# A change to a kernel

A Trainium2 kernel in raw Bass for eight cores. Each change is traced through the code before it is run; then its result is given, and at the end why.

## The inputs

From the reference program:

~~~python
kernel_name = 'mk_hybrid_d2_jaxref_r8_0025a0'
~~~

The reference program's inputs, by name, type and shape, before any split over the cores:

~~~text
L0_attn_a_x: float32 [4, 512, 128]
L0_attn_a_Wq: float32 [128, 128]
L0_attn_a_bq: float32 [128]
L0_attn_a_Wk: float32 [128, 128]
L0_attn_a_bk: float32 [128]
L0_attn_a_Wv: float32 [128, 128]
L0_attn_a_bv: float32 [128]
L0_attn_a_Wo: float32 [128, 128]
L0_attn_a_bo: float32 [128]
L0_attn_b_w_cq: float32 [128, 96]
L0_attn_b_g_qnorm: float32 [96]
L0_attn_b_w_dq_nope: float32 [96, 512]
L0_attn_b_w_dq_rope: float32 [96, 1024]
L0_attn_b_w_ckv: float32 [128, 32]
L0_attn_b_g_kvnorm: float32 [32]
L0_attn_b_w_dk_nope: float32 [32, 512]
L0_attn_b_w_dv: float32 [32, 512]
L0_attn_b_w_krope: float32 [128, 64]
L0_attn_b_w_imp: float32 [128, 1]
L0_attn_b_w_selk: float32 [128, 1536]
L0_attn_b_w_selv: float32 [128, 512]
L0_attn_b_w_wink: float32 [128, 1536]
L0_attn_b_w_winv: float32 [128, 512]
L0_attn_b_w_gate: float32 [128, 3]
L0_attn_b_w_proj: float32 [512, 128]
L0_ffn_n1_w: float32 [128]
L0_ffn_n2_w: float32 [128]
L0_ffn_wq: float32 [128, 128]
L0_ffn_wk: float32 [128, 128]
L0_ffn_wv: float32 [128, 128]
L0_ffn_wo: float32 [128, 128]
L0_ffn_qn_w: float32 [8]
L0_ffn_kn_w: float32 [8]
L0_ffn_gate_w: float32 [4, 128]
L0_ffn_e0_up: float32 [256, 128]
L0_ffn_e0_down: float32 [128, 256]
L0_ffn_e1_w1: float32 [256, 128]
L0_ffn_e1_w2: float32 [256, 128]
L0_ffn_e1_down: float32 [128, 256]
L0_ffn_e2_l1: float32 [256, 128]
L0_ffn_e2_l2: float32 [256, 256]
L0_ffn_e2_l3: float32 [256, 256]
L0_ffn_e2_l4: float32 [128, 256]
L0_ffn_e3_down: float32 [128, 128]
L0_ffn_e3_up: float32 [256, 128]
L0_ffn_e3_out: float32 [128, 256]
L1_attn_a_Wq: float32 [128, 128]
L1_attn_a_bq: float32 [128]
L1_attn_a_Wk: float32 [128, 128]
L1_attn_a_bk: float32 [128]
L1_attn_a_Wv: float32 [128, 128]
L1_attn_a_bv: float32 [128]
L1_attn_a_Wbeta: float32 [128, 128]
L1_attn_a_bbeta: float32 [128]
L1_attn_a_Walpha: float32 [128, 128]
L1_attn_a_balpha: float32 [128]
L1_attn_b_w_qkv: float32 [128, 3072]
L1_attn_b_w_gates: float32 [128, 16]
L1_attn_b_w_out: float32 [1024, 128]
L1_ffn_weight: float32 [128, 128]
L1_ffn_bias: float32 [128]
~~~

## The kernel

This version passes the check below. Parts that the changes do not touch are left out, as marked.

~~~python
from contextlib import ExitStack
import numpy as np
from concourse import mybir
F32 = mybir.dt.float32
BF16 = mybir.dt.bfloat16
ALU = mybir.AluOpType
ACT = mybir.ActivationFunctionType
AX = mybir.AxisListType
P = 128
BATCH, SEQ, D = 4, 512, 128
CORES = 8
NT = SEQ // P
# ... lines 13 to 37 left out
    at, out = 0, {}
    for name, rows, cols in table:
# ... lines 40 to 82 left out
def linear_attention(nc, m, x, weights, tables):
# ... lines 84 to 87 left out
    with ExitStack() as ctx:
# ... lines 89 to 92 left out
        with nc.Block() as block:
# ... lines 94 to 104 left out
            def _(pe):
# ... lines 106 to 118 left out
                for t in range(NT):
                    pe.matmul(m.ps[1 + t][:, 0:384], m.YT[:, t * P:(t + 1) * P], m.w["a_wqkv"],
                              start=False, stop=True, skip_group_check=True).then_inc(s["proj"], 1)
                def turn(g):
                    for k, pad in enumerate((m.Kp, m.Qp)):
# ... lines 124 to 130 left out
                        mm.then_inc(s["turned"], 1)
                def scores(g):
                    pe.wait_ge(s["laid"], 2 * g + 2)
                    if g:
                        pe.wait_ge(s["masked"], 4 * g)
# ... lines 136 to 140 left out
                    mm.then_inc(s["scores"], 1)
# ... lines 142 to 151 left out
                def values(g):
# ... lines 153 to 159 left out
                    pe.wait_ge(s["masked"], 4 * g + 4)
# ... lines 161 to 165 left out
                    mm.then_inc(s["numden"], 1)
# ... lines 167 to 171 left out
                for g in range(NG):
# ... lines 173 to 177 left out
                    if g + 2 == NG:
                        pe.wait_ge(s["laid"], 2 * NG)
                        for t in range(NT):
                            pe.matmul(m.ps[7][:, t * P:(t + 1) * P], m.ones[0:1, 0:P],
                                      m.w["a_brow"][:, 384:512], start=(t == 0), stop=False,
                                      skip_group_check=True)
# ... lines 184 to 187 left out
            def _(act):
# ... lines 189 to 199 left out
                def lay(g):
                    act.wait_ge(s["turned"], 2 * g + 1)
                    act.copy(keys_of(g), m.ps[6][:]).then_inc(s["laid"], 1)
                    act.wait_ge(s["turned"], 2 * g + 2)
# ... lines 204 to 211 left out
            def _(dve):
# ... lines 213 to 235 left out
                def masks(g):
                    if g >= 2:
                        dve.wait_ge(s["numden"], g - 1)
# ... lines 239 to 243 left out
                    dve.wait_ge(s["scores"], g + 1)
                    for j in range(4):
                        dve.tensor_tensor(weights_of(g, j).rearrange("p (c i) -> p c i", c=NT),
                                          m.ps[j][:].rearrange("p (c i) -> p c i", c=NT),
                                          m.t["upto"].unsqueeze(1).to_broadcast([P, NT, P]),
                                          ALU.mult).then_inc(s["masked"], 1)
# ... lines 250 to 269 left out
                pool.tensor_copy(m.identb[:], m.t["ident"])
# ... lines 271 to 282 left out
def take_numden(act, m, s, g):
    act.wait_ge(s["numden"], g + 1)
    act.copy(m.Aall[:, g, :], m.ps[5][:]).then_inc(s["numden_out"], 1)
def invert(dve, m, s, g, eps=0.0):
    dve.wait_ge(s["numden_out"], g + 1)
    if g:
        dve.wait_ge(s["normed"], g)
    dve.transpose(m.R[:], m.Aall[:, g, :]).then_inc(s["den_turned"], 1)
    dve.wait_ge(s["den_turned"], g + 1)
    dens, small = m.R[:].rearrange("p (n r) -> p n r", r=32)[:, :, 8], m.g16b[:]
    if eps:
        dve.tensor_scalar(small, dens, eps, None, ALU.add).then_inc(s["den_eps"], 1)
        dve.wait_ge(s["den_eps"], g + 1)
        dens = small
    dve.reciprocal(small, dens).then_inc(s["rden"], 1)
def widen(engine, m, s, g):
    engine.wait_ge(s["rden"], g + 1)
    engine.tensor_copy(m.A[:].rearrange("p (n r) -> p n r", r=32), m.g16b[:].unsqueeze(2).to_broadcast([P, 16, 32])
                       ).then_inc(s["rden_wide"], 1)
def turn_back(dve, m, s, g):
    dve.wait_ge(s["rden_wide"], g + 1)
    dve.transpose(m.R[:], m.A[:]).then_inc(s["spread"], 1)
def scale_nums(engine, m, s, g):
    engine.wait_ge(s["spread"], g + 1)
    engine.tensor_tensor(m.Aall[:, g, :], m.Aall[:, g, :], m.R[:], ALU.mult).then_inc(s["normed"], 1)
# ... lines 308 to 314 left out
def project(pe, m, s, bank, weights, started=False):
    for g in range(NG):
        pe.wait_ge(s["normed"], g + 1)
# ... lines 318 to 326 left out
HEAD_COLS = 1280
def unit_cols(u):
    return sum(WIDTH[kt] for kt, _ in UNITS[u])
def score_max(pe, m, q, k, before, done, tiles=range(NT), places=range(NT), bank_of=lambda m, place: m.ps[place % 2]):
    for place in places:
        before(place)
        i = tiles[place]
        bank = bank_of(m, place)
        pe.matmul(bank[:, 0:(i + 1) * P], q[:, i * P:(i + 1) * P], k[:, 0:(i + 1) * P],
                  start=True, stop=False, skip_group_check=True)
        pe.matmul(bank[:, i * P:(i + 1) * P], m.identb[:], m.mask_qk[:], start=False, stop=True,
                  skip_group_check=True).then_inc(done, 1)
def score_unit(pe, m, q, k, u, bank, done):
    for n, (kt, at) in enumerate(UNITS[u]):
        pe.matmul(bank[:, at:at + WIDTH[kt]], k[:, kt * P:(kt + 1) * P], q[:, kt * P:SEQ],
                  start=(n == 0), stop=False, skip_group_check=True)
        mm = pe.matmul(bank[:, at:at + P], m.identb[:], m.mask_kq[:], start=False, stop=True,
                       skip_group_check=True)
# ... lines 345 to 347 left out
def rms_scalar_sum(act, m, s, after=None):
# ... lines 349 to 356 left out
def rms_vector(dve, m, s):
# ... lines 358 to 360 left out
    dve.reciprocal(m.rstd[:], m.std[:]).then_inc(s["sq_rstd"], 1)
# ... lines 362 to 365 left out
def rms_tensor(pe, m, s, bank):
    for t in range(NT):
        pe.wait_ge(s["h_ready"], t + 1)
        pe.transpose(m.ps[bank][:, t * P:(t + 1) * P], m.H[:, t, :], m.ident).then_inc(s["h_turned"], 1)
# ... lines 370 to 390 left out
TURNS = head_turns()
# ... lines 392 to 398 left out
def maxima_at(n):
    early = {-1: [0, 1, 2], 0: [3], 1: [4, 5]}
    return early[n] if n in early else [n + LOOK_AHEAD] if n + LOOK_AHEAD < 16 else []
def ffn_attention(nc, m):
# ... lines 403 to 410 left out
    probs = m.big[:].rearrange("p (n c) -> p n c", c=HEAD_COLS)
# ... lines 412 to 415 left out
    with ExitStack() as ctx:
# ... lines 417 to 420 left out
        with nc.Block() as block:
# ... lines 422 to 441 left out
            def _(pe):
# ... lines 443 to 448 left out
                def turn(i):
                    what, pair, _ = TURNS[i]
# ... lines 451 to 460 left out
                    mm.then_inc(s["turned"], 1)
# ... lines 462 to 475 left out
                def second(n, units):
                    wait_laid(pe, s, TURN_AT["max", n // 2])
                    for u in units:
                        if 3 * n + u >= 2:
                            pe.wait_ge(s["probs"], 3 * n + u - 1)
                        score_unit(pe, m, queries[:, n // 2, :], keys[:, n, :], u, m.ps[2 + (3 * n + u) % 2], s["scores"])
                def values(g, tiles):
                    if g:
                        pe.wait_ge(s["numden_out"], g)
                    for kt in tiles:
                        pe.wait_ge(s["probs"], 12 * g + 10 + [kt in [i for i, _ in unit] for unit in UNITS].index(True))
# ... lines 487 to 490 left out
                    if NT - 1 in tiles:
                        mm.then_inc(s["numden"], 1)
# ... lines 493 to 521 left out
            def _(act):
# ... lines 523 to 526 left out
                for half in range(2):
# ... lines 528 to 534 left out
                    act.wait_ge(s["head_mean"], half + 1)
                    act.activation(m.hstd[:, r], m.hmean[:, r], ACT.Sqrt).then_inc(s["head_std"], 1)
                warm(act, m, ACT.Exp)
                def lay(i):
                    what, pair, _ = TURNS[i]
                    act.wait_ge(s["turned"], i + 1)
# ... lines 541 to 569 left out
                for n in range(16):
                    for u in range(3):
                        act.wait_ge(s["scores"], 3 * n + u + 1)
                        act.activation(probs[:, n % 6, UNIT_AT[u]:UNIT_AT[u] + unit_cols(u)],
                                       m.ps[2 + (3 * n + u) % 2][:, 0:unit_cols(u)], ACT.Exp, scale=scale
                                       ).then_inc(s["probs"], 1)
# ... lines 576 to 585 left out
            def _(dve):
# ... lines 587 to 597 left out
                dve.reciprocal(roots, roots).then_inc(s["ln_rstd"], 1)
# ... lines 599 to 603 left out
                def head_sums(half):
# ... lines 605 to 609 left out
                    dve.wait_ge(s["head_sum"], 2 * half + 2)
                    dve.tensor_scalar(m.hmean[:, r], flat(m.hsum)[:, r], 0.125, FFN_EPS, ALU.mult, ALU.add
                                      ).then_inc(s["head_mean"], 1)
                def norm_heads(half):
                    r = slice(64 * half, 64 * half + 64)
                    dve.wait_ge(s["head_std"], half + 1)
                    dve.reciprocal(flat(m.hsum)[:, r], m.hstd[:, r]).then_inc(s["head_rstd"], 1)
                    dve.wait_ge(s["head_rstd"], half + 1)
                    for t in (2 * half, 2 * half + 1):
                        dve.wait_ge(s["vcopy"], t + 1)
                        dve.tensor_tensor(qk[:, :, t, :, :],
                                          m.ps[1 + t][:, 0:256].rearrange("p (n j d) -> p n j d", j=2, d=8),
                                          m.hsum[:, t, :].rearrange("p (n j) -> p n j", j=2).unsqueeze(3)
                                          .to_broadcast([P, 16, 2, 8]), ALU.mult).then_inc(s["normed_qk"], 1)
# ... lines 624 to 630 left out
                def split(n, part):
# ... lines 632 to 637 left out
                    dve.tensor_copy(hi_q, q.unsqueeze(2).to_broadcast([P, rows, 3, 8])).then_inc(s["hi_q"], 1)
# ... lines 639 to 667 left out
                for n in range(16):
# ... lines 669 to 672 left out
                    for i, (what, pair, after) in enumerate(TURNS):
                        if after == n and LAID[i] != "laid":
                            dve.wait_ge(s["turned"], i + 1)
# ... lines 676 to 707 left out
def experts(nc, m, quantize_weight):
    with ExitStack() as ctx:
        s, used = sems(nc, ctx, "moe", RMS_SEMS + "gate_sum logits gmax gshift gexp gsum grec probs gt "
                       "eq eqlow rank_terms rank kept topsum topeps toprec weights hidden_sum hidden gated out_sum "
                       "mixed residual chain weight_ready weight_turned weight_laid")
        with nc.Block() as block:
# ... lines 714 to 717 left out
            def _(pe):
# ... lines 719 to 723 left out
                for n, (name, sources, w, at, func) in enumerate(HIDDEN):
# ... lines 725 to 738 left out
                    while outs and outs[0][0] == n:
# ... lines 740 to 747 left out
                        for t in range(NT):
# ... lines 749 to 751 left out
                            mm = pe.matmul(m.ps[6 + done % 2][:, r], m.hid[:, TILE[b], r],
                                           m.w[w][:, P:256], start=False, stop=True,
                                           skip_group_check=True)
                        mm.then_inc(s["out_sum"], 1)
                        done += 1
                if quantize_weight:
                    pe.wait_ge(s["weight_ready"], 1)
                    pe.wait_ge(s["hidden"], len(HIDDEN))
                    pe.transpose(m.ps[0][:, 0:P], m.PT[:, 0, P:2 * P], m.ident).then_inc(s["weight_turned"], 1)
# ... lines 761 to 779 left out
            def _(dve):
# ... lines 781 to 794 left out
                dve.reciprocal(m.g4b[:], m.g4[:]).then_inc(s["grec"], 1)
                dve.wait_ge(s["grec"], 1)
                dve.tensor_tensor(te(m.g16), te(m.g16b), over(m.g4b[:]), ALU.mult
                                  ).then_inc(s["probs"], 1)
                dve.wait_ge(s["probs"], 1)
# ... lines 800 to 822 left out
                dve.reciprocal(m.g4b[:], m.g4[:]).then_inc(s["toprec"], 1)
# ... lines 824 to 888 left out
for at, item in enumerate(maxima(0)):
# ... lines 890 to 906 left out
def latent_attention(nc, m, mw):
    scale = 96 ** -0.5
    X = m.banks[:, 0:4, :]
    with ExitStack() as ctx:
# ... lines 911 to 950 left out
        with nc.Block() as block:
# ... lines 952 to 982 left out
            def _(pe):
# ... lines 984 to 986 left out
                def put(item):
# ... lines 988 to 1010 left out
                    elif kind == "before":
# ... lines 1012 to 1014 left out
                        for t in range(1, NT):
                            mm = pe.matmul(bank[:, t:4], m.ones[:], m.small[:, 20:24 - t], start=False, stop=True,
                                           skip_group_check=True)
# ... lines 1018 to 1028 left out
                    elif kind == "max":
# ... lines 1030 to 1039 left out
                        cols = (i + 1) * P
# ... lines 1041 to 1044 left out
                        mm = pe.matmul(tiles[:, :, i * P:cols], m.identb[:],
                                       m.mask_qk[:].unsqueeze(1).to_broadcast([P, len(heads), P]), start=False, stop=True,
                                       skip_group_check=True)
# ... lines 1048 to 1069 left out
                def scores(n, u, parts):
                    g, x = QUADS[n]
                    if 0 in parts:
                        if 3 * n + u:
                            pe.wait_ge(s["probs"], exps_count(n, u) - 2)
# ... lines 1075 to 1089 left out
                    if 3 in parts:
                        mm.then_inc(s["scores"], 1)
                def values(n, u, tiles, last):
# ... lines 1093 to 1097 left out
                    if n and u == 0:
                        pe.wait_ge(s["num_out"], n)
                        pe.wait_ge(s["den_out"], n)
                    v = m.V1 if x == LATENT else m.VW
                    for kt in tiles:
                        at = dict(UNITS[u])[kt]
                        for bank in (4, 5) if n == LAST else (4,):
                            for j in range(4):
                                mm = pe.matmul(m.ps[bank][32 * j:32 * j + 32, kt * P:SEQ],
                                               v[:, kt, 4 * g + j, :] if bank == 4 else m.ones[:, 0:32],
                                               m.probs[u][:, j, at:at + WIDTH[kt]], start=(kt == 0), stop=(kt == 2),
                                               skip_group_check=True)
                    if last:
                        mm.then_inc(s["read"], 1)
                def denominators(n):
                    pe.wait_ge(s["summed"], 3 * n + 3)
                    for j in range(4):
                        mm = pe.matmul(m.ps[5][32 * j:32 * j + 32, P:SEQ], m.ones[:, 0:32], m.den_sum[:, j, P:SEQ],
                                       start=True, stop=True, skip_group_check=True)
                    mm.then_inc(s["read"], 1)
# ... lines 1118 to 1122 left out
                def latents():
# ... lines 1124 to 1142 left out
                    mm.then_inc(s["turned"], 1)
# ... lines 1144 to 1184 left out
                pe.wait_ge(s["probs"], exps_count(n, 2))
                for g in range(NG):
                    pe.wait_ge(s["normed"], min(2 * g + 2, n))
# ... lines 1188 to 1193 left out
                for t in range(NT):
                    mm = pe.matmul(m.ps[0][:, t * P:(t + 1) * P], m.nums[n % 2][:, t * P:(t + 1) * P],
                                   m.w["m_proj"][:, 3 * P:4 * P], start=False, stop=True,
                                   skip_group_check=True)
                mm.then_inc(s["out_sum"], 1)
            @block.scalar
            def _(act):
# ... lines 1201 to 1253 left out
                def exponentials(n, u):
                    act.wait_ge(s["scores"], scores_count(n, u))
# ... lines 1256 to 1258 left out
                    cols = unit_cols(u)
                    for j in (0, 2):
                        act.activation(m.probs[u][:, j:j + 2, 0:cols], X[:, j:j + 2, 0:cols], ACT.Exp, scale=scale
                                       ).then_inc(s["probs"], 1)
                def take_num(n):
                    act.wait_ge(s["read"], 3 * n + 3)
                    if n >= 2:
                        act.wait_ge(s["normed"], n - 1)
                    act.copy(m.nums[n % 2], m.ps[4]).then_inc(s["num_out"], 1)
# ... lines 1268 to 1282 left out
                act.wait_ge(s["turned"], 1)
                act.activation(m.NCT, m.ps[7][:], ACT.Copy, scale=m.w["m_gqkv"]).then_inc(s["laid"], 1)
                warm(act, m, ACT.Exp)
                for item in OPENING:
                    if not by_vector(item):
                        if item == ("v1", 0):
                            act.wait_ge(s["gates"], 1)
# ... lines 1290 to 1322 left out
            def _(dve):
                def take(item):
                    kind, bank = item[0], ring(item)
                    wait_filled(dve, item)
                    if kind in ("q", "win"):
# ... lines 1328 to 1332 left out
                        done = dve.tensor_tensor(m.R2[part], bank, m.t["rope_s"], ALU.mult)
# ... lines 1334 to 1363 left out
                    elif kind == "vs":
                        done = dve.scalar_tensor_tensor(
# ... lines 1366 to 1384 left out
                def invert(n):
                    dve.wait_ge(s["read"], 3 * n + 3)
                    if n:
                        dve.wait_ge(s["spread"], n)
                    dve.transpose(m.turned, m.ps[5]).then_inc(s["den_out"], 1)
                    dve.wait_ge(s["den_out"], n + 1)
                    dens = m.turned.rearrange("p (n r) -> p n r", r=32)[:, :, 0]
                    dve.reciprocal(m.g16b[:], dens).then_inc(s["rden"], 1)
                def turn_back(n):
                    dve.wait_ge(s["rden"], n + 1)
                    dve.tensor_copy(m.turned.rearrange("p (n r) -> p n r", r=32),
                                    m.g16b[:].unsqueeze(2).to_broadcast([P, 16, 32])).then_inc(s["rden_wide"], 1)
                    dve.wait_ge(s["rden_wide"], n + 1)
                    if n >= 2:
                        dve.wait_ge(s["normed"], n - 1)
                    dve.transpose(m.dens[n % 2], m.turned).then_inc(s["spread"], 1)
                def scale_picked(g):
# ... lines 1402 to 1405 left out
                    dve.reciprocal(m.g64b[:, 0:16], sums).then_inc(s["picked_rden"], 1)
# ... lines 1407 to 1413 left out
                def squares():
                    dve.wait_ge(s["latent"], NT)
                    dve.tensor_copy(m.R[:, 0:2 * P], m.ps[3][:, 0:2 * P]).then_inc(s["copied"], 1)
# ... lines 1417 to 1428 left out
                def rope_key(half, to, table):
                    dve.wait_ge(s["krope"], half + 1)
                    dve.scalar_tensor_tensor(to, m.ps[(0, 4)[half]], 1.0 / 16, m.t[table], ALU.mult, ALU.mult
                                             ).then_inc(s["rope_parts"], 1)
                def norm_latents():
                    dve.wait_ge(s["roots"], 1)
                    dve.reciprocal(m.small[:, 56:64], m.small[:, 40:48]).then_inc(s["rroots"], 1)
# ... lines 1436 to 1440 left out
                def spread_key(half):
                    r = slice(32 * half, 32 * half + 32)
                    dve.wait_ge(s["k_ready"], half + 1)
# ... lines 1444 to 1456 left out
                def scale_gates():
# ... lines 1458 to 1460 left out
                    dve.tensor_scalar(m.gates[:], m.small[:, 52:55], m.small[:, 16:17], None, ALU.mult
                                      ).then_inc(s["gates"], 1)
# ... lines 1463 to 1539 left out
                dve.wait_ge(s["num_out"], n + 1)
                dve.wait_ge(s["spread"], n + 1)
                dve.tensor_tensor(m.nums[n % 2], m.nums[n % 2], m.dens[n % 2], ALU.mult).then_inc(s["last"], 1)
# ... lines 1543 to 1545 left out
            def _(pool):
# ... lines 1547 to 1553 left out
                def cut(n, u):
                    pool.wait_ge(s["probs"], exps_count(n, u))
# ... lines 1556 to 1559 left out
                def add(n, u):
                    pool.wait_ge(s["cut"], cuts_count(n, u))
                    for kt, at in UNITS[u]:
# ... lines 1563 to 1569 left out
                        else:
                            pool.wait_ge(s["summed"], 3 * n + (1, 0, 2, 1)[kt])
                        pool.tensor_tensor(to, before, m.probs[u][:, :, at:at + WIDTH[kt]], ALU.add).then_inc(s["summed"], 1)
                def norm(n):
                    g, x = QUADS[n]
                    num, den = m.nums[n % 2], m.dens[n % 2]
                    pool.wait_ge(s["spread"], n + 1)
                    pool.wait_ge(s["num_out"], n + 1)
                    if x == LATENT:
                        pool.tensor_tensor(m.Aall[:, g, :], num, den, ALU.mult).then_inc(s["normed"], 1)
                    else:
                        pool.tensor_tensor(num, num, den, ALU.mult).then_inc(s["part"], 1)
                        pool.wait_ge(s["part"], g + 1)
                        pool.tensor_tensor(m.Aall[:, g, :], m.Aall[:, g, :], num, ALU.add).then_inc(s["normed"], 1)
                def join(g):
                    pool.wait_ge(s["normed"], 2 * g + 1 if g else 2)
# ... lines 1586 to 1589 left out
                pool.tensor_tensor(m.KR[0], m.KR[0], m.Q[:, 4, :], ALU.subtract).then_inc(s["k_ready"], 1)
                pool.wait_ge(s["rope_parts"], 4)
                pool.tensor_tensor(m.KR[1], m.KR[1], m.Q[:, 3, :], ALU.add).then_inc(s["k_ready"], 1)
# ... lines 1593 to 1612 left out
def gated_attention(nc, m):
# ... lines 1614 to 1623 left out
    with ExitStack() as ctx:
# ... lines 1625 to 1627 left out
        with nc.Block() as block:
# ... lines 1629 to 1632 left out
            def _(pe):
# ... lines 1634 to 1642 left out
                for h in range(2):
# ... lines 1644 to 1647 left out
                    mm.then_inc(s["scores"], 1)
# ... lines 1649 to 1708 left out
            def _(dve):
# ... lines 1710 to 1772 left out
                for h in range(2):
                    dve.wait_ge(s["decay"], NT * (h + 1))
                    dve.wait_ge(s["scores"], h + 1)
# ... lines 1776 to 1790 left out
HALVES = 2
# ... lines 1792 to 1821 left out
def quantized_linear(nc, m, sw=None, out_row=None):
    x, tiles = (m.X, NT) if out_row is None else (m.XS, QT)
    cols, half = tiles * P, tiles * P // HALVES
    with ExitStack() as ctx:
        s, used = sems(nc, ctx, "fp6", LN_SEMS + "weights chain ready turned laid out_sum residual")
        with nc.Block() as block:
# ... lines 1828 to 1838 left out
            def _(dve):
                ln_vector(dve, m, s, x, tiles)
                dve.wait_ge(s["ln_y"], tiles)
                quantize(dve, s["chain"], s["ready"], flat(m.Y)[:, 0:cols], m.H.rearrange("p t d -> p (t d)")[:, 0:cols],
                         [m.PT[:, n, :] for n in range(4)], m.small, cols, HALVES)
                for h in range(HALVES):
                    dve.wait_ge(s["out_sum"], h + 1)
                    r = slice(h * half, (h + 1) * half)
                    dve.tensor_tensor(flat(x)[:, r], flat(x)[:, r], m.ps[1 + 2 * h][:, 0:half], ALU.add
                                      ).then_inc(s["residual"], 1)
            @block.tensor
            def _(pe):
                for h in range(HALVES):
                    for t in range(tiles // HALVES):
                        pe.matmul(m.ps[1 + 2 * h][:, t * P:(t + 1) * P], m.ones[0:1, 0:P], m.w["q_brow"],
                                  start=(t == 0), stop=False, skip_group_check=True)
                for h in range(HALVES):
                    pe.wait_ge(s["ready"], h + 1)
                    for t in range(tiles // HALVES):
                        mm = pe.transpose(m.ps[2 * h][:, t * P:(t + 1) * P], m.H[:, tiles // HALVES * h + t, :], m.ident)
                    mm.then_inc(s["turned"], 1)
                for h in range(HALVES):
                    pe.wait_ge(s["laid"], h + 1)
                    for t in range(tiles // HALVES):
                        mm = pe.matmul(m.ps[1 + 2 * h][:, t * P:(t + 1) * P], m.YT[:, h * half + t * P:h * half + (t + 1) * P],
                                       m.WQT[:], start=False, stop=True, skip_group_check=True)
                    mm.then_inc(s["out_sum"], 1)
            @block.scalar
            def _(act):
                ln_scalar(act, m, s, tiles)
                for h in range(HALVES):
                    act.wait_ge(s["turned"], h + 1)
                    act.copy(m.YT[:, h * half:(h + 1) * half], m.ps[2 * h][:, 0:half]).then_inc(s["laid"], 1)
        retire(m, ctx, used)
SOFTCAP = 50.0
QT = 2
OWN_TILES = [(0, 3), (1, 2)]
HEAD_P = 768
HP_AT = [0, 256, 512, 640]
HP_WIDTH = [256, 256, 128, 128]
CAP_UNITS = [[0, 1], [2, 3]]
CAP_BANKS = [[2, 3], [6, 7]]
PAIRS = 8
S_COLS = PAIRS * 3 * P + 4 * P + P
def own_rows_of(dve, pick, out, x, s, done):
    dve.tensor_scalar(out[:], x[:, 0:NT:3, :], pick[:, 0:1], None, ALU.mult).then_inc(s[done], 1)
    dve.wait_ge(s[done], 1)
    dve.scalar_tensor_tensor(out[:], x[:, 1:3, :], pick[:, 1:2], out[:], ALU.mult, ALU.add
                             ).then_inc(s[done], 1)
def capped_attention(nc, m):
    b = Named()
    b.w = m.hid[:, 0:6, :].rearrange("p n c -> p (n c)").rearrange("p (g c) -> p g c", g=PAIRS)
    b.q = [m.B1[:, n, :] for n in range(2)]
    b.k = [m.PT[:, n, :] for n in range(2)]
# ... lines 1893 to 1905 stand in the diff
            def _(sp):
                clear_stale(sp, m)
            @block.gpsimd
# ... lines 1909 to 1915 stand in the diff
                ln_tensor(pe, m, s, 2)
                pe.wait_ge(s["picks"], 2)
                pe.wait_ge(s["own_y"], 2)
                for t in range(QT):
                    mm = pe.transpose(m.ps[3][:, t * P:(t + 1) * P], m.YS[:, t, :], m.ident)
                mm.then_inc(s["own_turned"], 1)
                keep_warm(pe, m, m.ps[7], 2)
                def project_qk(g):
                    if g:
                        pe.wait_ge(s["v_laid"], g)
                    pe.matmul(m.ps[0][:, 0:256], b.w[:, g, 0:P], b.yst, start=True, stop=True)
                    if g:
                        pe.wait_ge(s["qk_laid"], 2 * g)
                    pe.matmul(m.ps[1][:], b.w[:, g, P:2 * P], m.YT[:], start=True, stop=True
# ... lines 1930 to 1936 left out
                def scores(g):
                    pe.wait_ge(s["qk_laid"], 2 * g + 2)
                    for u, tiles in enumerate(CAP_UNITS):
                        if g:
                            pe.wait_ge(s["tanhs"], 4 * g - 2 + 2 * u)
                        for kt in tiles:
                            at = HP_AT[kt] - HP_AT[tiles[0]]
                            for j in range(2):
                                r = slice(64 * j, 64 * j + 64)
                                mm = pe.matmul(m.ps[CAP_BANKS[u][j]][:, at:at + HP_WIDTH[kt]],
                                               b.k[g % 2][r, kt * P:(kt + 1) * P],
                                               b.q[g % 2][r, 256 - HP_WIDTH[kt]:256], start=True, stop=True)
                        mm.then_inc(s["scores"], 1)
                def values(g):
                    pe.wait_ge(s["masked"], 4 * g + 4)
                    pe.wait_ge(s["v_laid"], g + 1)
                    if g:
# ... lines 1954 to 1970 stand in the diff
                          ).then_inc(s["gate_sum"], 1)
                project_qk(0)
                project_v(0)
                pe.wait_ge(s["gates"], 1)
                scores(0)
                project_qk(1)
                project_v(1)
                for g in range(PAIRS):
                    if g + 1 < PAIRS:
                        scores(g + 1)
# ... lines 1981 to 1994 stand in the diff
                ln_scalar(act, m, s)
                ln_copy(act, m, s, 2)
                act.wait_ge(s["own_turned"], 1)
                act.copy(b.yst, m.ps[3][:, 0:256]).then_inc(s["own_yt"], 1)
# ... lines 1999 to 2019 stand in the diff
                take_num(PAIRS - 1)
            @block.vector
            def _(dve):
                ln_vector(dve, m, s)
                dve.wait_ge(s["ln_y"], NT)
                own_rows_of(dve, m.t["pick"], m.YS, m.Y, s, "own_y")
                own_rows_of(dve, m.t["pick"], m.XS, m.X, s, "own_x")
                def lay_qk(g):
                    dve.wait_ge(s["qk"], g + 1)
                    if g >= 2:
                        dve.wait_ge(s["scores"], 2 * g - 2)
                    dve.tensor_copy(b.q[g % 2], m.ps[0][:, 0:256]).then_inc(s["qk_laid"], 1)
                    dve.tensor_copy(b.k[g % 2], m.ps[1][:]).then_inc(s["qk_laid"], 1)
# ... lines 2033 to 2044 stand in the diff
                                      ).then_inc(s["masked"], 1)
                    last = p[:, HP_AT[3]:HP_AT[3] + P]
                    dve.tensor_tensor(last, last, mask[:, 3 * P:4 * P], ALU.mult).then_inc(s["masked"], 1)
                lay_qk(0)
# ... lines 2049 to 2080 stand in the diff
        retire(m, ctx, used)
def ffn(nc, m, quantize_weight=False):
    ffn_attention(nc, m)
    experts(nc, m, quantize_weight)
def batch_row(nc, m, out_row, x, weights, tables, m_weights, s_weights):
    linear_attention(nc, m, x, weights, tables)
    ffn(nc, m, quantize_weight=True)
    latent_attention(nc, m, m_weights)
    ffn(nc, m)
    gated_attention(nc, m)
    quantized_linear(nc, m, sw=s_weights)
    capped_attention(nc, m)
    quantized_linear(nc, m, out_row=out_row)
    m.stale.close()
def more_memory(sb, m, b12):
# ... lines 2096 to 2099 left out
    wide = sb("probs", [P, 3, 3, SEQ])
    m.probs_wide = wide
    cols = wide[:].rearrange("p h u c -> p (h u c)")
    m.S = cols[:, 0:768].rearrange("p (g c n) -> p g c n", g=2, c=3)
# ... lines 2104 to 2114 left out
    spread = m.Kp[:].rearrange("p t h d -> p (t h d)").bitcast(BF16).rearrange("p (j n) -> p j n", n=SEQ)
    m.KWB = sb("KWB", [P, 4, SEQ], BF16)
    m.stage, m.latent_stage = [spread[:, 0:3, :], spread[:, 3:6, :]], spread[:, 6, :]
    m.KR = [m.Q[:, 6, :], m.Q[:, 7, :]]
# ... lines 2119 to 2125 left out
    m.turned = big[:, spare + 512 * 6:spare + 512 * 7]
    m.probs = [cols[:, 0:2048].rearrange("p (j c) -> p j c", j=4), cols[:, 2048:4096].rearrange("p (j c) -> p j c", j=4),
# ... lines 2128 to 2130 left out
    m.nums, m.dens = ([own[:], big[:, spare + 512 * n:spare + 512 * n + 512]] for n, own in ((4, m.A), (5, m.R)))
# ... lines 2132 to 2134 left out
    m.small, m.own, m.gates = sb("small", [P, 64]), sb("own", [P, 20]), sb("gates", [P, 3])
    m.XS, m.YS = (m.hid[:, n, 0:QT * P].rearrange("p (t d) -> p t d", t=QT) for n in (8, 9))
    m.pick8 = m.hid[:, 10, 0:72]
    m.SELT = cols[:, 4096:4096 + P]
    m.den_sum = sb("den_sum", [P, 4, SEQ])
# ... lines 2140 to 2149 left out
        m.banks = ctx.enter_context(nc.psum_tensor("bank", [P, 8, 512], F32))
        m.ps = [m.banks[:, i, :] for i in range(8)]
# ... lines 2152 to 2155 left out
        m.ident = m.t["ident"]
# ... lines 2157 to 2163 left out
        m.Q = sb("Q", [P, 2 * NG, SEQ])
# ... lines 2165 to 2168 left out
        m.R, m.A = sb("R", [P, SEQ]), sb("A", [P, SEQ])
# ... lines 2170 to 2172 left out
def pack(table, parts):
    at, cols = offsets(table)
# ... lines 2175 to 2190 left out
def tables(place):
# ... lines 2192 to 2198 left out
    return pack(TABLES, {
        "ident": np.eye(P), "mask_qk": np.where(q > k, NEG, 0.0), "mask_kq": np.where(q < k, NEG, 0.0),
        "upto": k <= q, "before": k < q, "block": (k // 32) == (q // 32),
        "rope_c": np.tile(cos, (4, 1)), "rope_s": np.tile(sin, (4, 1)),
        "below": q < k,
        "iota": np.tile(np.arange(32), (P, 1)),
        "pick": np.tile(np.arange(2) == place, (P, 1)),
        "lower4": np.tile((e[None, :] < e[:, None]).reshape(1, 16), (P, 1)),
# ... lines 2207 to 2211 left out
def kernel(**inputs):
# ... lines 2213 to 2216 left out
    host = {name: np.ascontiguousarray(a) for name, a in host_arrays(**inputs).items()}
    x = host.pop("x")
    own = {name: host.pop(name) for name in ("tables", "s_weights")}
    cores = [dict(host, x=np.ascontiguousarray(x[c // 2]),
                  **{name: np.ascontiguousarray(a[c % 2]) for name, a in own.items()}) for c in range(CORES)]
    args = [nc.dram_tensor(name, cores[0][name].shape, F32, kind="ExternalInput").ap()
            for name in ("x", "weights", "tables", "m_weights", "s_weights")]
    args.append(nc.dram_tensor("out", (QT * P, D), F32, kind="ExternalOutput").ap())
    program(nc, *args)
    results = run_bass_kernel_spmd(nc, cores, core_ids=list(range(CORES))).results
    out = np.empty((BATCH, NT, P, D), np.float32)
    for c in range(CORES):
        out[c // 2, list(OWN_TILES[c % 2])] = results[c]["out"].reshape(QT, P, D)
    return out.reshape(BATCH, SEQ, D)
def host_arrays(**inputs):
    v = {n: np.asarray(a) for n, a in inputs.items()}
# ... lines 2233 to 2237 left out
    side = lambda *ws: np.concatenate(ws, axis=1)
    weights = pack(WEIGHTS, {
        "a_wqkv": side(a["Wq"].T, a["Wk"].T, a["Wv"].T), "a_wo": head_rows(a["Wo"].T),
        "a_brow": np.concatenate([a["bq"], a["bk"], a["bv"], a["bo"]]),
        "f_wqkv": side(f["wq"].T, f["wk"].T, f["wv"].T), "f_wo": head_rows(f["wo"].T),
        "f_n1": f["n1_w"], "f_n2": f["n2_w"], "f_qn": np.tile(f["qn_w"], (P, 1)), "f_kn": np.tile(f["kn_w"], (P, 1)),
# ... lines 2244 to 2248 left out
        "m_cq": b["w_cq"], "m_ckv": b["w_ckv"], "m_krope": np.concatenate([np.tile(half, (1, 4)) for half in np.split(b["w_krope"], 2, axis=1)], axis=1),
        "m_imp": np.tile(b["w_imp"], (1, P)), "m_gate": b["w_gate"], "m_gqkv": np.concatenate([b["g_qnorm"], b["g_kvnorm"]]),
        "m_dv": np.concatenate([np.zeros((96, 512), np.float32), b["w_dv"]]), "m_selv": b["w_selv"], "m_winv": b["w_winv"],
        "m_proj": b["w_proj"].reshape(NG, P, D).transpose(1, 0, 2),
        "g_wqk": side(g["Wq"].T, g["Wk"].T),
        "g_wkvab": side(g["Wk"].T, g["Wv"].T, g["Wbeta"].T, g["Walpha"].T),
        "g_bcol": np.stack([g["bq"], g["bk"]], axis=1),
        "g_brow": np.tile(np.concatenate([g["bk"], g["bv"], g["bbeta"], g["balpha"]]), (P, 1)),
        "s_wout": h["w_out"].reshape(8, P, D).transpose(1, 0, 2),
        "q_w": v["L1_ffn_weight"], "q_brow": v["L1_ffn_bias"],
    })
    m_weights = np.zeros((NG, P, M_COLS), np.float32)
    nope = np.concatenate([b["w_dq_rope"].reshape(96, 16, 64), b["w_dq_nope"].reshape(96, 16, 32)], axis=2)
    win, sel = rope_order(b["w_wink"], 16), rope_order(b["w_selk"], 16)
    for grp in range(NG):
        hs = slice(4 * grp, 4 * grp + 4)
        m_weights[grp, 96:P, 3 * 384:] = b["w_dk_nope"][:, 128 * grp:128 * grp + 128]
        for n, w in enumerate((nope, win, sel)):
# ... lines 2267 to 2273 stand in the diff
~~~

## The check

Each version is built for the chip and then run in the instruction-level simulator with its race detector on. The run must end, and the outputs must be finite and agree with the reference within bounds. A version can fail by a data race, a semaphore race, a deadlock, NaN or inf, wrong values, a read of memory that it has not written, or a refusal by the build. The simulator fills memory that was never written with NaN and refuses most reads of bytes that still belong to an earlier tile.

## Change 1, to the kernel above

~~~diff
--- before.py
+++ after.py
@@ -1893,13 +1893,21 @@
     b.v = [m.PT[:, 2 + n, :].rearrange("p (t c) -> p t c", t=NT) for n in range(2)]
     b.num = m.Q[:, 0:4, :].rearrange("p n c -> p (n c)").rearrange("p (g c) -> p g c", g=PAIRS)
     b.probs = m.probs_wide[:].rearrange("p h u c -> p (h u c)").rearrange("p (n c) -> p n c", c=HEAD_P)
-    b.gate, b.den, b.turned = (m.A[:, 0:256], m.A[:, 256:512], m.R[:, 0:256])
-    b.spread = [m.R[:, 256:512], m.Q[:, 4, 0:256]]
+    b.gate, b.den = m.A[:, 0:256], m.A[:, 256:512]
+    b.rden = [m.R[:, 0:256], m.R[:, 256:512]]
+    b.more = m.den_sum[:].rearrange("p j c -> p (j c)")[:, 0:2 * HEAD_P].rearrange("p (n c) -> p n c", c=HEAD_P)
     b.yst = m.Q[:, 5, 0:256]
     scale = 64 ** -0.5
+    def probs_of(g, j):
+        return b.probs[:, 2 * (g % 3) + j, :] if g % 3 < 2 else b.more[:, j, :]
+    def den_rows(g, j):
+        return 32 * (2 * j + g % 2)
+    def spread_of(g):
+        bank = ((1, 0), (3, 6))[g // 4][g % 4 // 2]
+        return m.ps[bank][:, 256 * (g % 2):256 * (g % 2) + 256]
     with ExitStack() as ctx:
         s, used = sems(nc, ctx, "cap", LN_SEMS + "picks own_x own_y own_turned own_yt gate_sum gates qk qk_laid v v_laid "
-                       "scores tanhs probs masked numden num_out den den_turned rden rden_back spread normed "
+                       "scores tanhs probs masked nums dens num_out den rden spread normed "
                        "out_sum residual")
         with nc.Block() as block:
             @block.sync
@@ -1909,7 +1917,7 @@
             def _(pool):
                 pool.memset(m.pick8, 0.0).then_inc(s["picks"], 1)
                 pool.wait_ge(s["picks"], 1)
-                pool.memset(m.pick8[:, 0:72:8], 1.0).then_inc(s["picks"], 1)
+                pool.memset(m.pick8[:, 0:72:4], 1.0).then_inc(s["picks"], 1)
             @block.tensor
             def _(pe):
                 keep_warm(pe, m, m.ps[7], 8)
@@ -1954,17 +1962,46 @@
                         pe.wait_ge(s["num_out"], g)
                     for kt in range(NT):
                         cols = slice(256 - HP_WIDTH[kt], 256)
-                        for j, what in ((0, "num"), (1, "den"), (1, "num"), (0, "den")):
-                            p = b.probs[:, 2 * (g % 2) + j, HP_AT[kt]:HP_AT[kt] + HP_WIDTH[kt]]
+                        for j in range(2):
                             r = slice(64 * j, 64 * j + 64)
-                            if what == "num":
-                                pe.matmul(m.ps[4][r, cols], b.v[g % 2][:, kt, r], p, start=(kt == 0),
-                                          stop=(kt == NT - 1), skip_group_check=True)
-                            else:
-                                mm = pe.matmul(m.ps[5][r, cols], m.pick8[:, (8 - g) % 8:(8 - g) % 8 + 64], p,
-                                               start=(kt == 0 and g == 0),
-                                               stop=(kt == NT - 1 and g == PAIRS - 1), skip_group_check=True)
-                    mm.then_inc(s["numden"], 1)
+                            mm = pe.matmul(m.ps[4][r, cols], b.v[g % 2][:, kt, r],
+                                           probs_of(g, j)[:, HP_AT[kt]:HP_AT[kt] + HP_WIDTH[kt]], start=(kt == 0),
+                                           stop=(kt == NT - 1), skip_group_check=True)
+                    mm.then_inc(s["nums"], 1)
+                def denominators(i):
+                    if i == 2:
+                        pe.wait_ge(s["den"], 1)
+                    for kt in range(NT):
+                        cols = slice(256 - HP_WIDTH[kt], 256)
+                        for g in (2 * i, 2 * i + 1):
+                            for j in range(2):
+                                at = den_rows(g, j)
+                                mm = pe.matmul(m.ps[5][at:at + 32, cols], m.pick8[:, (4 - i) % 4:(4 - i) % 4 + 32],
+                                               probs_of(g, j)[:, HP_AT[kt]:HP_AT[kt] + HP_WIDTH[kt]],
+                                               start=(kt == 0 and i % 2 == 0), stop=(kt == NT - 1 and i % 2 == 1),
+                                               skip_group_check=True)
+                    mm.then_inc(s["dens"], 1)
+                def spread(g):
+                    pe.wait_ge(s["rden"], g // 4 + 1)
+                    if g < 4:
+                        pe.wait_ge(s["v_laid"], PAIRS)
+                    else:
+                        pe.wait_ge(s["tanhs"], 4 * PAIRS)
+                    for j in range(2):
+                        at = den_rows(g, j)
+                        mm = pe.matmul(spread_of(g)[64 * j:64 * j + 64, :],
+                                       m.ident[at:at + 32, at + g // 2:at + g // 2 + 1].to_broadcast([32, 64]),
+                                       b.rden[g // 4][at:at + 32, :], start=True, stop=True, skip_group_check=True)
+                    mm.then_inc(s["spread"], 1)
+                def output(g):
+                    pe.wait_ge(s["normed"], g + 1)
+                    if g == 0:
+                        pe.wait_ge(s["tanhs"], 4 * PAIRS)
+                    for t in range(QT):
+                        mm = pe.matmul(m.ps[2][:, t * P:(t + 1) * P], b.num[:, g, t * P:(t + 1) * P],
+                                       m.w["s_wout"][:, g * P:(g + 1) * P], start=(g == 0 and t == 0),
+                                       stop=(g == PAIRS - 1), skip_group_check=True)
+                    return mm
                 pe.wait_ge(s["ln_yt"], 1)
                 pe.wait_ge(s["own_yt"], 1)
                 pe.matmul(m.ps[6][:, 0:256], m.hid[:, 7, 0:P], b.yst, start=True, stop=True
@@ -1981,14 +2018,19 @@
                     if g + 2 < PAIRS:
                         project_qk(g + 2)
                     values(g)
+                    if g % 2:
+                        denominators(g // 2)
                     if g + 2 < PAIRS:
                         project_v(g + 2)
-                for g in range(PAIRS):
-                    pe.wait_ge(s["normed"], g + 1)
-                    for t in range(QT):
-                        mm = pe.matmul(m.ps[2][:, t * P:(t + 1) * P], b.num[:, g, t * P:(t + 1) * P],
-                                       m.w["s_wout"][:, g * P:(g + 1) * P], start=(g == 0 and t == 0),
-                                       stop=(g == PAIRS - 1), skip_group_check=True)
+                    if g == PAIRS - 2:
+                        for early in range(4):
+                            spread(early)
+                for g in range(4):
+                    output(g)
+                for g in range(4, PAIRS):
+                    spread(g)
+                for g in range(4, PAIRS):
+                    mm = output(g)
                 mm.then_inc(s["out_sum"], 1)
             @block.scalar
             def _(act):
@@ -1999,21 +2041,22 @@
                 act.wait_ge(s["gate_sum"], 1)
                 act.activation(b.gate, m.ps[6][:, 0:256], ACT.Exp, scale=-1.0).then_inc(s["gates"], 1)
                 def take_num(g):
-                    act.wait_ge(s["numden"], g + 1)
+                    act.wait_ge(s["nums"], g + 1)
                     act.copy(b.num[:, g, :], m.ps[4][:, 0:256]).then_inc(s["num_out"], 1)
                 for g in range(PAIRS):
-                    if g >= 2:
-                        act.wait_ge(s["numden"], g - 1)
+                    if g >= 3:
+                        act.wait_ge(s["nums"], g - 2)
+                        act.wait_ge(s["dens"], (g - 3) // 2 + 1)
                     for u, tiles in enumerate(CAP_UNITS):
                         act.wait_ge(s["scores"], 2 * g + u + 1)
                         at, cols = HP_AT[tiles[0]], sum(HP_WIDTH[kt] for kt in tiles)
                         for j in range(2):
-                            act.activation(b.probs[:, 2 * (g % 2) + j, at:at + cols],
+                            act.activation(probs_of(g, j)[:, at:at + cols],
                                            m.ps[CAP_BANKS[u][j]][:, 0:cols], ACT.Tanh, scale=scale / SOFTCAP
                                            ).then_inc(s["tanhs"], 1)
                     for j in range(2):
                         act.wait_ge(s["tanhs"], 4 * g + 3 + j)
-                        p = b.probs[:, 2 * (g % 2) + j, :]
+                        p = probs_of(g, j)
                         act.activation(p, p, ACT.Exp, scale=SOFTCAP).then_inc(s["probs"], 1)
                     if g:
                         take_num(g - 1)
@@ -2033,12 +2076,12 @@
                 def lay_v(g):
                     dve.wait_ge(s["v"], g + 1)
                     if g >= 2:
-                        dve.wait_ge(s["numden"], g - 1)
+                        dve.wait_ge(s["nums"], g - 1)
                     dve.tensor_copy(b.v[g % 2].rearrange("p t c -> p (t c)"), m.ps[0][:]
                                     ).then_inc(s["v_laid"], 1)
                 def mask(n):
                     dve.wait_ge(s["probs"], n + 1)
-                    p = b.probs[:, 2 * (n // 2 % 2) + n % 2, :]
+                    p = probs_of(n // 2, n % 2)
                     three = p.rearrange("p (t c) -> p t c", c=256)[:, :, 0:P]
                     mask = m.hid[:, 6, :]
                     dve.tensor_tensor(three, three, mask[:, 0:3 * P].rearrange("p (t c) -> p t c", c=P), ALU.mult
@@ -2049,32 +2092,31 @@
                 lay_v(0)
                 lay_qk(1)
                 lay_v(1)
+                def invert_half(half):
+                    dve.wait_ge(s["dens"], 2 * half + 2)
+                    dve.wait_ge(s["gates"], 1)
+                    dve.scalar_tensor_tensor(b.den, b.gate, 1.0, m.ps[5][:, 0:256], ALU.add, ALU.mult
+                                             ).then_inc(s["den"], 1)
+                    dve.wait_ge(s["den"], half + 1)
+                    dve.reciprocal(b.rden[half], b.den).then_inc(s["rden"], 1)
+                    dve.wait_ge(s["rden"], half + 1)
+                def normalise(g):
+                    dve.wait_ge(s["spread"], g + 1)
+                    dve.wait_ge(s["num_out"], g + 1)
+                    dve.tensor_tensor(b.num[:, g, :], b.num[:, g, :], spread_of(g), ALU.mult).then_inc(s["normed"], 1)
                 for g in range(PAIRS):
                     mask(2 * g)
                     mask(2 * g + 1)
                     if g + 2 < PAIRS:
                         lay_qk(g + 2)
                         lay_v(g + 2)
-                dve.wait_ge(s["numden"], PAIRS)
-                dve.wait_ge(s["gates"], 1)
-                dve.scalar_tensor_tensor(b.den, b.gate, 1.0, m.ps[5][:, 0:256], ALU.add, ALU.mult
-                                         ).then_inc(s["den"], 1)
-                dve.wait_ge(s["den"], 1)
-                dve.transpose(b.turned, b.den).then_inc(s["den_turned"], 1)
-                dve.wait_ge(s["den_turned"], 1)
-                eight = b.turned.rearrange("p (n r) -> p n r", r=32)[:, :, 0:8]
-                dve.reciprocal(eight, eight).then_inc(s["rden"], 1)
-                dve.wait_ge(s["rden"], 1)
-                dve.transpose(b.den, b.turned).then_inc(s["rden_back"], 1)
-                dve.wait_ge(s["rden_back"], 1)
-                for g in range(PAIRS):
-                    if g >= 2:
-                        dve.wait_ge(s["normed"], g - 1)
-                    dve.stream_shuffle(b.spread[g % 2], b.den, [g] * 32).then_inc(s["spread"], 1)
-                    dve.wait_ge(s["spread"], g + 1)
-                    dve.wait_ge(s["num_out"], g + 1)
-                    dve.tensor_tensor(b.num[:, g, :], b.num[:, g, :], b.spread[g % 2], ALU.mult
-                                      ).then_inc(s["normed"], 1)
+                    if g == 4:
+                        invert_half(0)
+                for g in range(4):
+                    normalise(g)
+                invert_half(1)
+                for g in range(4, PAIRS):
+                    normalise(g)
                 dve.wait_ge(s["out_sum"], 1)
                 dve.wait_ge(s["own_x"], 2)
                 dve.tensor_tensor(flat(m.XS), flat(m.XS), m.ps[2][:, 0:256], ALU.add).then_inc(s["residual"], 1)
@@ -2267,7 +2309,7 @@
             parts = w[:, hs].reshape(w.shape[0], 4, 3, 32).transpose(0, 2, 1, 3)
             m_weights[grp, 0:w.shape[0], 384 * n:384 * n + 384] = parts.reshape(w.shape[0], 384)
     qkv = h["w_qkv"].reshape(P, 3, PAIRS, P).transpose(0, 2, 1, 3).reshape(P, PAIRS * 3 * P)
-    gate = np.tile(h["w_gates"].reshape(P, PAIRS, 2).transpose(0, 2, 1)[:, :, None, :], (1, 1, 8, 1)).reshape(P, P)
+    gate = np.tile(h["w_gates"].reshape(P, PAIRS // 2, 2, 2).transpose(0, 3, 2, 1)[:, :, :, None, :], (1, 1, 1, 8, 1)).reshape(P, P)
     s_weights = np.stack([np.concatenate([qkv, own_mask(place), gate], axis=1) for place in range(2)])
     return {"x": v["L0_attn_a_x"], "weights": weights, "tables": np.stack([tables(0), tables(1)]), "m_weights": m_weights,
             "s_weights": s_weights}
~~~

### Trace

1. Hunks in order.
- `b.turned` and `b.spread` go. `b.rden` is the two halves of `m.R`, `b.more` is 1536 columns of `m.den_sum`. `probs_of`, `den_rows` and `spread_of` are new.
- Semaphore names: `numden` splits into `nums` and `dens`; `den_turned` and `rden_back` go.
- `pick8` takes ones at a step of 4 instead of 8.
- PE: `values` fills bank 4 only. `denominators(i)` fills bank 5 by quadrant, `spread(g)` fills banks 1, 0, 3, 6, and `output(g)` fills bank 2.
- PE loop: denominators after odd g, spreads 0 to 3 after g = 6, the rest after the loop.
- ACT: waits on `nums` and `dens`; three probability slots.
- DVE: `lay_v` waits on `nums`; `invert_half` and `normalise` replace the transposes and shuffles.
- Host: gate columns are re-ordered.

2. Probability slots. `probs_of(g, j)` gives slots 0,1 for g%3=0, 2,3 for g%3=1, and `b.more` for g%3=2. `wide` holds 3·3·512 = 4608 columns, six slots of 768, and four are used. `den_sum` has 2048 columns and 1536 are used. The tanh units write 0:512 and 512:768, so each slot is fully written before Exp, mask and the matmuls. Reuse at g = 3 overwrites the slot of g = 0: `nums >= 1` and `dens >= (0)//2+1 = 1`. `denominators(0)` reads g = 0 and 1. At g = 5 the old slot is g = 2, needing `dens >= 2`, which is `denominators(1)`. At g = 7 the old slot is g = 4, needing `dens >= 3`. The counts cover every reader.

3. Does the `dens` wait make a cycle? ACT at g = 3 needs `denominators(0)`, which follows `values(1)` in PE's loop g = 1. That needs masks up to 8, made from g = 1, and `num_out` 1 from ACT's g = 1. PE's `scores(2)` there needs tanhs 6, already issued. ACT at g = 5 needs `denominators(1)` after `values(3)`; PE's `scores(4)` at that trip needs tanhs of g = 3. ACT at g = 7 needs `denominators(2)` in PE's trip 5, which waits for `den >= 1`. DVE gives that after its trip 4: `lay_qk(6)` and `lay_v(6)` need projections from PE's trip 4, and `dens >= 2` is met at PE's trip 3. The chain advances, so no deadlock appears.

4. Layout of bank 5. `den_rows`: j=0 gives 0 (even g) or 32 (odd g); j=1 gives 64 or 96. So each (g, j) of one i owns one quadrant, and one accumulation group sits in each quadrant. The stationary is `m.pick8[:, (4 - i) % 4:(4 - i) % 4 + 32]`, with ones at columns 0, 4, 8 up to 68.
- i = 0: start 0, ones at output rows 0, 4, ..., 28.
- i = 1: start 3, column 4 is row 1, ones at rows 1, 5, ..., 29.
- i = 2: start 2, rows 2, 6, ..., 30.
- i = 3: start 1, rows 3, 7, ..., 31.
Row at + g//2 therefore holds the sum for g. The host's gate column is 64j + 32·parity + 4·rep + i, which matches. `spread` selects `at + g // 2`, which also matches. Stationary and moving operands of `spread` both start at partition `at`, and outputs start at 0 or 64, so the operands look legal.

5. What do the unselected rows hold when a half is inverted? The flag is `start=(kt == 0 and i % 2 == 0)`. In half 0, i = 0 with kt = 0 covers `cols` 0:256 and all 32 rows of each quadrant. The Trainium skill's PSUM page states that a `first_mm` matmul clears the bits and overwrites its output. Rows with r%4 = 0 receive sums, and the other rows receive products with zero columns, that is 0.0. Then i = 1 adds sums to rows r%4 = 1 and 0.0 to the rest. After `dens` = 2, rows r%4 = 2 and 3 of every quadrant hold exactly 0.0. Their sums come only from i = 2 and 3, which are issued later: `denominators(2)` itself waits for `den >= 1`.

6. `invert_half(0)` runs `scalar_tensor_tensor(b.den, b.gate, 1.0, m.ps[5][:, 0:256], ALU.add, ALU.mult)` on all 128 partitions. The gate is Exp plus 1, finite, so (gate+1)·0.0 = 0.0 in those rows. `dve.reciprocal(b.rden[half], b.den)` then computes 1/0, which is inf, in 16 rows of each quadrant. No epsilon is added and no line restricts the partitions. The removed code had eight offsets in a step-8 pattern and inverted only after all eight pairs, so every row was nonzero; that property is lost by inverting at half time with four offsets.

7. Could the selection keep the infinities out? `spread(0)` with j = 0 multiplies `m.ident[0:32, 0:1]` broadcast to [32, 64] by `b.rden[0][0:32, :]`. The contraction runs over all 32 partitions: 1·rden[0] + 0·rden[1] + 0·inf (row 2) + 0·inf (row 3) and so on. 0·inf is NaN, so all 64 rows by 256 columns of the spread are NaN. `normalise(0)` multiplies `b.num[:, 0, :]` by it, `output(0)` sums it into bank 2, and the residual into `m.XS` is NaN.

8. Half 1 repeats it. i = 2 has start true, so rows r%4 = 0 and 1 are overwritten with 0.0, and `rden[1]` is inf there.

9. Bank sharing of the spreads. Spreads 4 and 5 use columns 0:256 and 256:512 of bank 3. `normalise(4)` waits only for `spread >= 5`, while PE goes straight on to `spread(5)` in the same bank and quadrants. By the PSUM page a DVE read and a TensorE write at disjoint columns of one bank × quadrant collide. The same holds for 6 and 7 in bank 6, and for spreads 0 to 3, although those are issued before DVE's masks of g = 7 are likely done. This overlap comes after `invert_half(1)`, and whether the detector counts disjoint columns is not shown.

10. Remaining buffers. Banks 1 and 0 for early spreads: `v_laid >= 8` follows `lay_qk(7)` and `lay_v(7)` in DVE's order, so their last readers are past. Banks 2, 3 and 6 are taken after tanhs 32, the last reads of the scores. `b.den` is rewritten in half 1 after the DVE's own wait on `rden`. Bank 4 refills wait for `num_out >= g`. These close.

11. Weighing: the infinity arises in `invert_half(0)` on every schedule, becomes NaN in the first spread and reaches the output. names the infinity first; the bank overlap on spreads 4 and 5 is later. The forecast is a failure by inf and NaN.

Verdict before the run: it produces NaN or inf (chance of passing: 4 in 100).

### Result

The version produced NaN or inf.

~~~text
NonfiniteError: R has 4096 nonfinite elements, 50%
~~~

## Trying a fix

Steps 5 to 7 found it: the message's 4096 of 8192 elements fit one 32-row, 256-column `b.rden` operand, 16 rows infinite. Each half needs every row summed. Ones at step 2 supply that; the start columns 0, 3, 2, 1 alternate parity, and half 1 (step 8) is cured too.

~~~diff
--- before.py
+++ after.py
@@ -1918,5 +1918,5 @@
                 pool.memset(m.pick8, 0.0).then_inc(s["picks"], 1)
                 pool.wait_ge(s["picks"], 1)
-                pool.memset(m.pick8[:, 0:72:4], 1.0).then_inc(s["picks"], 1)
+                pool.memset(m.pick8[:, 0:72:2], 1.0).then_inc(s["picks"], 1)
             @block.tensor
             def _(pe):
~~~

Pairs i = 0 and 2 now fill even rows, i = 1 and 3 odd rows, so each half inverts positive sums only. Row `at + g // 2` keeps its pair and its own gate; other rows carry a wrong gate but stay finite and meet zeros of `m.ident`. No count or space changes. The remaining risk is step 9: a spread written while the vector engine reads its bank neighbour, if the detector judges whole banks. Chance of passing: 86 in 100.

The patched version failed with a data race.

~~~text
PsumBankConflict: PSUM bank conflict (core 0): PE WRITE(bank) and the earlier PE WRITE(bank) both use PSUM bank 1, partitions 0-31, and nothing orders them: the earlier instruction is PE instruction #2733 and engine PE is only synchronized with PE instructions through #2716. PSUM collision: two Tensor Engine matmuls from different row tiles (stationary operands at SBUF partitions 0 and 32, tiling mode 32x64) write the same PSUM bank quadrant (partitions 0-63 and 0-63) without ordering. The PE array runs different row tiles of one tiling mode concurrently; on trn2 this is NRT error 1004 (PSUM_COLLISION) at 4 or more fp32 columns per matmul and silently wrong sums at 1-2 columns. Order the two with a semaphore wait, or put them on different banks. (neuron-cc's scheduler fences such pairs, in a pass concourse does not run; Tile serializes the accesses to each PSUM bank.)
[cut]
~~~

### A second try, on top of the first

The run stops on a PSUM bank conflict instead of infinities; the first fault appears cured and one it hid now shows. In bank 1, `spread(0)` contracts from row 0 and `spread(1)` from row 32 by `den_rows`, both writing partitions 0-63. They follow each other with no wait: earlier #2733 lies past #2716. Disjoint columns do not separate row tiles. The other pairs, in banks 0, 3 and 6, repeat this. PE must wait for the even spread before the odd. Since the check judges whole banks, step 9's overlap needs mending too: `normalise` of an even g reads while the odd spread may still write. It has to wait for both. Waits suffice in place; eight separate banks are unavailable. The message is cut after its advice.

~~~diff
--- before.py
+++ after.py
@@ -1988,4 +1988,6 @@
                     else:
                         pe.wait_ge(s["tanhs"], 4 * PAIRS)
+                    if g % 2:
+                        pe.wait_ge(s["spread"], g)
                     for j in range(2):
                         at = den_rows(g, j)
@@ -2102,5 +2104,5 @@
                     dve.wait_ge(s["rden"], half + 1)
                 def normalise(g):
-                    dve.wait_ge(s["spread"], g + 1)
+                    dve.wait_ge(s["spread"], g // 2 * 2 + 2)
                     dve.wait_ge(s["num_out"], g + 1)
                     dve.tensor_tensor(b.num[:, g, :], b.num[:, g, :], spread_of(g), ALU.mult).then_inc(s["normed"], 1)
~~~

`spread >= g` at odd g counts the partner's last matmul, so its row tiles are finished. The two matmuls inside one spread write different quadrants. The vector engine waits for 2, 4, 6 or 8, after which no spread returns to that bank. No spread depends on `normalise`, while `output` follows the first four, so no cycle arises. The risk is a further hidden conflict or a value error in lines not reached before. Chance of passing: 88 in 100.

The patched version passed the check.

The passing run confirms both repairs together; the patched version was not run on a chip. It cures the faults and gives up overlap between paired spreads and between an odd spread and `normalise`. No run tested the `normalise` wait alone: the conflict shown was between two PE writes. "No spread depends on `normalise`" is false: `spread(4)` to `spread(7)` follow `output(3)`, which waits for `normed` 4. No cycle follows, since `normalise(3)` needs four spreads. "The check judges whole banks" is too wide: the message names a bank and the partitions of one quadrant, and within these disjoint columns do not help. "Other rows carry a wrong gate" holds for half of the rows only: in half 0 the rows with r%4 = 0 or 1, and in half 1 those with r%4 = 2 or 3, carry the gate of the pair they sum.

## Why change 1 failed

The first rule is arithmetic in the code: a reciprocal over all 128 rows needs a nonzero value in each, and 1/0 gives the inf that the message counts. The 0·inf of the contraction would follow, and the message does not show it. What a chip's reciprocal gives for 0, or its matmul for 0·inf, was not run. Before the change all eight windows were filled before one reciprocal.

The second rule is in the Trainium skill's PSUM page: TensorE writes from different row tiles of one tiling mode may not meet in one bank and quadrant at the same time, and software has to order them. The same page makes a TensorE write beside a VectorE read there a collision. Queue order alone does not keep two row tiles apart. Before the change the reciprocals were spread by `stream_shuffle` from `b.den` into `b.spread`, both in SBUF, so no spread touched a PSUM bank.

The trace in hindsight. The forecast was right for the first fault. Steps 5 and 6 decided it. The NaN that step 7 forecasts is not shown by the run. Step 3 is false in one place: "PE's `scores(2)` there needs tanhs 6" covers only u = 0; u = 1 waits for 4·2 − 2 + 2 = 8, which ACT's g = 1 also supplies, so the conclusion holds.

Step 9 saw the shared banks but weighed only the DVE read against the PE write. The conflict that the run reported is between two PE writes of different row tiles, which no step names; step 4 found the operands of `spread` legal without asking what start partitions 0 and 32 do in one bank. Step 9's own overlap was not reported by a run. It comes after `invert_half(1)` only for spreads 4 to 7, because `normalise(0)` to `normalise(3)` stand before that call. The patched version orders both kinds of pair.

To carry over. When a reciprocal over a whole accumulator is moved to a half-way point, check that every row it covers already holds a nonzero sum, because a one-hot matmul over those rows does not mask an inf. When matmuls take operands from different row tiles of one tiling mode, check also that no two of them meet in one PSUM bank and quadrant without a wait or an explicit drain.
